# A change to a kernel

A Trainium2 kernel in raw Bass. Each change is traced through the code before it is run; then its result is given, and at the end why.

## The inputs

From the reference program:

~~~python
kernel_name = 'mk_adj_ffn_d1_adj_r2_ca9358'
_drawn_inputs = setup_inputs
def setup_inputs(seed: int=0):
    np.random.seed(seed)
    _w = jnp.asarray
    def _rec_inputs():
        import jax
        import jax.numpy as jnp
        _gk = jax.random.key(seed)
        x = -0.0002928 + 1 * jax.random.normal(jax.random.fold_in(_gk, 1), (64, 128, 128), jnp.float32)
        _w = (1.0 + jnp.arange(128, dtype=jnp.float32)) ** (-0.5)
        _w = _w / _w.mean()
        _pij = jnp.clip(0.015625 * _w[:, None] * _w[None, :], 0.0, 1.0)
        _a = jax.random.uniform(jax.random.fold_in(_gk, 2), (64, 128, 128)) < _pij
        _af = _a.astype(jnp.float32)
        adj = _af
        return (x, adj)
    x, adj = _rec_inputs()
    def _L0_gnn_setup():
        import jax, jax.numpy as jnp
        import numpy as np
        ALPHA = 0.2
        NEG = -9000000000000000.0
        key = jax.random.key(seed)
        k1, k2, k3, k4 = jax.random.split(key, 4)
        B, N, F_in, F_out = (8, 1024, 128, 128)
        x = jax.random.normal(k1, (B, N, F_in), dtype=jnp.float32)
        adj = (jax.random.uniform(k2, (B, N, N)) < 0.05).astype(jnp.float32)
        W = jax.random.normal(k3, (F_in, F_out), jnp.float32) * (1.414 * np.sqrt(2.0 / (F_in + F_out)))
        a = jax.random.normal(k4, (2 * F_out, 1), jnp.float32) * (1.414 * np.sqrt(2.0 / (2 * F_out + 1)))
        return {'input': x, 'adj': adj, 'W': W, 'a': a}
    _L0_gnn_all = _L0_gnn_setup()
    _L0_gnn_in = {k: v for k, v in _L0_gnn_all.items() if k in ('W', 'a')}
    del _L0_gnn_all
    def _L0_ffn_setup():
        import jax, jax.numpy as jnp
        import numpy as np
        TOP_K = 2
        key = jax.random.key(seed)
        ks = jax.random.split(key, 4)
        B, L, D, H, E = (8, 2048, 128, 512, 8)
        s = 0.02
        return {'x': jax.random.normal(ks[0], (B, L, D), jnp.float32), 'Wg': jax.random.normal(ks[1], (D, E), jnp.float32) * s, 'bg': jnp.zeros((E,), jnp.float32), 'W1': jax.random.normal(ks[2], (E, D, H), jnp.float32) * s, 'b1': jnp.zeros((E, H), jnp.float32), 'W2': jax.random.normal(ks[3], (E, H, D), jnp.float32) * s, 'b2': jnp.zeros((E, D), jnp.float32)}
    _L0_ffn_all = _L0_ffn_setup()
    _L0_ffn_in = {k: v for k, v in _L0_ffn_all.items() if k in ('Wg', 'bg', 'W1', 'b1', 'W2', 'b2')}
    del _L0_ffn_all
    return {'x': x, 'adj': adj, 'L0_gnn_W': _L0_gnn_in['W'], 'L0_gnn_a': _L0_gnn_in['a'], 'L0_ffn_Wg': _L0_ffn_in['Wg'], 'L0_ffn_bg': _L0_ffn_in['bg'], 'L0_ffn_W1': _L0_ffn_in['W1'], 'L0_ffn_b1': _L0_ffn_in['b1'], 'L0_ffn_W2': _L0_ffn_in['W2'], 'L0_ffn_b2': _L0_ffn_in['b2']}
def setup_inputs(seed=0):
    import zlib
    import numpy as np
    out = dict(_drawn_inputs(seed))
    spreads = {'L0_ffn_bg': (0.0, 0.1), 'L0_ffn_b1': (0.0, 0.595), 'L0_ffn_b2': (0.0, 0.1)}
    factors = {}
    for name, (base, spread) in spreads.items():
        noise = np.random.default_rng([zlib.crc32(name.encode()), seed]).standard_normal(out[name].shape)
        drawn = base * np.exp(spread * noise) if base else spread * noise
        out[name] = jnp.asarray(drawn.astype(out[name].dtype))
    for name, factor in factors.items():
        out[name] = (out[name] * factor).astype(out[name].dtype)
    return out
~~~

## The kernel

This version passes the check below. Parts that the changes do not touch are left out, as marked.

~~~python
from contextlib import ExitStack
import concourse.bass as bass
from concourse import mybir
ALU = mybir.AluOpType
ACT = mybir.ActivationFunctionType
AX = mybir.AxisListType
# ... lines 7 to 12 stand in the diff
EPS = 1e-5
LOW = -3.0e38
def gat_moe(nc, x, adj, W, a, Wg, bg, W1, b1, W2, b2, out):
    B, N, D = x.shape
    E, _, H = W1.shape
    T = B * N
    G = 4
    NB = B // G
    C = H // P
    K = 2
    TILES = RUN = 4
    QUAD = RUN * P
# ... lines 25 to 34 stand in the diff
    EXTRA = -(-(SORTED + SPARE * QUAD) // (BLANKS * P)) * BLANKS * P
# ... lines 36 to 41 stand in the diff
    adj_dram = adj.rearrange("(b g) n d -> b n g d", g=G)
    out_dram = out.rearrange("(b g) n d -> b n g d", g=G)
    with ExitStack() as ctx:
        def sb(name, shape, dt=F32):
            return ctx.enter_context(nc.sbuf_tensor(name, shape, dt))
        def sem(name):
            return ctx.enter_context(nc.semaphore(name))
# ... lines 49 to 56 stand in the diff
        lower = sb("lower", [P, P])
        w_gat_s = sb("w_gat_s", [P, D + 1])
        w_gat = w_gat_s[:, 0:D]
# ... lines 60 to 70 left out
        x_all = sb("x_all", [P, B, D])
        mask = sb("mask", [P, 2, G, N])
# ... lines 73 to 78 left out
        att = sb("att", [P, G, N])
# ... lines 80 to 100 left out
        att_a = sb("att_a", [P, G])
        att_b = sb("att_b", [P, G])
        SLOTS = 8
        pay = sb("pay", [P, SLOTS, G, ROW])
        logits = sb("logits", [P, B, E])
        MOST = 4 * G
        rev = sb("rev", [P, E])
        rev_i = sb("rev_i", [P, E], I32)
        work = sb("work", [P, 2, MOST, E])
        first = sb("first", [P, K, MOST])
        key = sb("key", [P, K, MOST])
        chosen = sb("chosen", [P, MOST, E])
        low_key = sb("low_key", [P, 2, MOST])
# ... lines 114 to 121 stand in the diff
        runs_i = sb("runs_i", [P, 2, PAIRS], I32)
        runs_end = sb("runs_end", [P, PAIRS])
        runs = sb("runs", [P, 2, PAIRS, 2])
        offset = sb("offset", [P, PAIRS])
        def per_pair(t, m):
            return t[:, 0:PAIRS * (m + 1)].rearrange("p (b g) -> p b g", g=m + 1)
        row_i = sb("row_i", [P, B], I32)
        token_i = sb("token_i", [P, B], I32)
        token = sb("token", [P, B])
        gap = sb("gap", [P, B])
# ... lines 132 to 145 stand in the diff
        place_i = sb("place_i", [P, NR], I32)
# ... lines 147 to 162 stand in the diff
        expert_i = sb("expert_i", [P, NR], I32)
        LOADS = 5
# ... lines 165 to 170 stand in the diff
        y_sb = sb("y_sb", [P, YS, TILES, D])
        XS = 8
        x_in = [sem(f"x_in{i}") for i in range(XS)]
        adj_in = [sem(f"adj_in{i}") for i in range(RING)]
        const_in, bias_in = sem("const_in"), sem("bias_in")
        w_in = [sem(f"w_in{i}") for i in range(WR)]
        w_out = [sem(f"w_out{i}") for i in range(WR)]
        w1_here = [sem(f"w1_here{i}") for i in range(WS)]
# ... lines 179 to 185 stand in the diff
        stats_made, mv_made, stats2_made, mv2_made = sem("stats_made"), sem("mv_made"), sem("stats2_made"), sem("mv2_made")
        log_made, guess_made, newton_step, back_made = sem("log_made"), sem("guess_made"), sem("newton_step"), sem("back_made")
        normed, normed2 = sem("normed"), sem("normed2")
        xT_done, xT_copied = sem("xT_done"), sem("xT_copied")
        h_done, h_copied = sem("h_done"), sem("h_copied")
        mask_made, counted = sem("mask_made"), sem("counted")
        soft_step, soft_exp, att_done = sem("soft_step"), sem("soft_exp"), sem("att_done")
        aT_done, aT_copied = sem("aT_done"), sem("aT_copied")
# ... lines 194 to 196 left out
        route, scanned, seated, runs_made, placed = sem("route"), sem("scanned"), sem("seated"), sem("runs_made"), sem("placed")
        token_set = sem("token_set")
        sent = [sem(f"sent{i}") for i in range(SLOTS)]
        pairs_spread, experts_known, runs_known = sem("pairs_spread"), sem("experts_known"), sem("runs_known")
        gap_exp, gates_made = sem("gap_exp"), sem("gates_made")
        xg_in = [sem(f"xg_in{i}") for i in range(LOADS)]
        dest_step, dest_made = sem("dest_step"), sem("dest_made")
        gT_done, gT_high, gT_low = sem("gT_done"), sem("gT_high"), sem("gT_low")
# ... lines 205 to 211 stand in the diff
        STEPS = NB + 6
        def wait(eng, semaphore, value):
            if value > 0:
                eng.wait_ge(semaphore, value)
        def flat(ap):
            return ap.rearrange("p g d -> p (g d)")
        def some(t, j):
            return t[:, j * G:(j + 1) * G, :]
# ... lines 220 to 225 left out
        def used(slot):
            return len(range(slot, NB, SLOTS))
# ... lines 228 to 231 left out
        def _(sp):
# ... lines 233 to 237 left out
            for t in range(NB):
# ... lines 239 to 243 left out
                if 0 <= e < E:
                    wait(sp, w_low, e - WR + 1)
                    sp.dma_start(w_raw[:, e % WR], W1[e]).then_inc(w_in[e % WR], 16)
                e = t - 5
                if 0 <= e < E:
                    sp.wait_ge(w_low, e + 1)
                    sp.dma_start(w_dram[e], w_parts[:, e % WR].bitcast(F32)).then_inc(w_out[e % WR], 16)
# ... lines 251 to 262 stand in the diff
                sp.dma_start(w1_now[:, i % WS].rearrange("p k h -> p (k h)").bitcast(F32),
                             w_dram[bass.ds(whose, 1)].rearrange("o p k h -> (o p) (k h)")).then_inc(w1_here[i % WS], 16)
                wait(sp, out_done, (i - WS + 1) * C)
                sp.dma_start(w2_now[:, i % WS].rearrange("p (c d) -> p c d", d=D),
                             W2[bass.ds(whose, 1)].rearrange("o (c p) d -> p (o c) d", p=P)).then_inc(w2_here[i % WS], 16)
# ... lines 268 to 275 stand in the diff
                sp.wait_ge(both_added, j + 1)
                if j + AHEAD < NB:
                    fetch(j + AHEAD)
                wait(sp, out_sent[j % AHEAD], j // AHEAD * 16)
# ... lines 280 to 283 left out
        def _(pool):
            pool.memset(ident[:], 0.0).then_inc(made, 1)
            pool.wait_ge(made, 1)
            pool.affine_select(out=ident[:], in_=ident[:], compare_op=ALU.not_equal, fill=1.0, base=0,
                               pattern=[[-1, P]], channel_multiplier=1).then_inc(ident_made, 1)
            pool.memset(eps[:], EPS)
            pool.memset(ones[:], 1.0)
# ... lines 291 to 297 stand in the diff
            pool.memset(lower[:], 1.0).then_inc(made, 1)
            pool.wait_ge(made, 2)
# ... lines 300 to 332 stand in the diff
                    pool.tensor_tensor(w_parts[:, e % WR, 1], w_raw[:, e % WR], w_parts[:, e % WR, 0].bitcast(F32), ALU.subtract
                                       ).then_inc(w_low, 1)
                if 0 <= t - 4 < NB:
                    j = t - 4
# ... lines 337 to 370 stand in the diff
                pool.wait_ge(y_copied, i + 1)
                for t in range(TILES):
                    pool.indirect_dma_start(
                        y_dram, bass.IndirectOffsetOnAxis(ap=dest[:, i % DESTS, t:t + 1], axis=0),
                        y_sb[:, i % YS, t, :], None).then_inc(scattered[i % YS], 16)
# ... lines 376 to 382 stand in the diff
            act.wait_ge(wT_done, 1)
            act.activation(w_gatT[:], bank[0][:, 0:P], ACT.Copy).then_inc(wT_copied, 1)
            act.wait_ge(ws_done, 1)
            act.activation(w_gat_s[:, D:D + 1], bank[1][:, 0:1], ACT.Copy).then_inc(ws_copied, 1)
# ... lines 387 to 390 left out
            for t in range(STEPS):
                def has(k):
                    return 0 <= t - k < NB
# ... lines 394 to 406 left out
                if has(1):
                    j = t - 1
                    act.wait_ge(back_made, t)
                    wait(act, xT_done, j - 1)
                    for g in range(G):
# ... lines 412 to 417 stand in the diff
                    wait(act, elu_made, j)
                    act.activation(flat(exp_u), bank[5 + j % 2][:], ACT.Exp).then_inc(u_exp, 1)
# ... lines 420 to 424 left out
                if has(4):
# ... lines 426 to 428 left out
                    for g in range(G):
                        last = act.activation(pay[:, j % SLOTS, g, 0:D], x_all[:, j * G + g, :], ACT.Identity,
                                              bias=back[:, (t - 1) % 2, 1, g:g + 1], scale=rstd[:, (t - 1) % 2, 1, g:g + 1])
# ... lines 432 to 447 left out
                if 0 <= e < E:
                    wait(act, w_out[e % WR], 16 * (e // WR))
                    act.wait_ge(w_in[e % WR], 16 * (e // WR) + 16)
                    act.activation(w_parts[:, e % WR, 0], w_raw[:, e % WR], ACT.Copy).then_inc(w_high, 1)
                if has(4):
                    j = t - 4
# ... lines 454 to 462 stand in the diff
                wait(act, pre_done, (q - 1) * C)
                act.activation(xT_hi[:, q % 2], bank[0][:], ACT.Copy).then_inc(gT_high, 1)
# ... lines 465 to 470 stand in the diff
                    act.wait_ge(pre_done, i * C + c + 1)
                    wait(act, out_done, (i - 2) * C + c + 1)
                    act.activation(act_h[:, i % 2, c], bank[1 + c][:], ACT.Gelu, bias=column(b1_cols, which_expert, c)
# ... lines 474 to 484 stand in the diff
        def _(dve):
            dve.wait_ge(const_in, 80)
            dve.tensor_tensor(a_sum[:], a_both[:, 0:1], a_both[:, 1:2], ALU.add).then_inc(a_summed, 1)
            dve.wait_ge(tables_made, 1)
            done = [0]
            def link(instruction):
                done[0] += 1
                instruction.then_inc(route, 1)
                dve.wait_ge(route, done[0])
            def choose(n):
                start, end = GROUPS[n]
                m = (end - start) * G
                graphs = slice(start * G, end * G)
                rev_all = rev[:].unsqueeze(1).to_broadcast([P, m, E])
                def over_experts(ap):
                    return ap.unsqueeze(2).to_broadcast([P, m, E])
                member = per_pair(member_s, m)
                source = logits[:, graphs]
                for k in range(K):
                    link(dve.tensor_reduce(first[:, k, 0:m], source, AX.X, ALU.max))
                    link(dve.tensor_tensor(work[:, 0, 0:m], source, over_experts(first[:, k, 0:m]), ALU.is_ge))
                    link(dve.tensor_tensor(work[:, 0, 0:m], work[:, 0, 0:m], rev_all, ALU.mult))
                    link(dve.tensor_reduce(key[:, k, 0:m], work[:, 0, 0:m], AX.X, ALU.max))
                    if k == 0:
                        link(dve.tensor_tensor(chosen[:, 0:m], over_experts(key[:, k, 0:m]), rev_all, ALU.is_equal))
                        link(dve.scalar_tensor_tensor(work[:, 1, 0:m], chosen[:, 0:m], LOW, logits[:, graphs],
                                                      ALU.mult, ALU.add))
                        source = work[:, 1, 0:m]
                dve.tensor_tensor(low_key[:, 0, 0:m], key[:, 0, 0:m], key[:, 1, 0:m], ALU.min)
                link(dve.tensor_tensor(low_key[:, 1, 0:m], key[:, 0, 0:m], key[:, 1, 0:m], ALU.max))
                link(dve.scalar_tensor_tensor(code[:, 0:m], low_key[:, 0, 0:m], float(E), low_key[:, 1, 0:m], ALU.mult, ALU.add))
                if m < MOST:
                    link(dve.memset(member[:, :, 0:1].rearrange("p b o -> p (b o)"), 0.0))
                link(dve.tensor_tensor(member[:, :, 1:m + 1], code[:, 0:m].unsqueeze(1).to_broadcast([P, PAIRS, m]),
                                       codes[:].unsqueeze(2).to_broadcast([P, PAIRS, m]), ALU.is_equal))
# ... lines 520 to 526 stand in the diff
                seats = bank[7][:, 0:PAIRS * m].rearrange("p (b g) -> p b g", g=m)
                totals = bank[7][:, PAIRS * m:PAIRS * m + PAIRS]
                lens, starts = runs[:, n % 2, :, 0], runs[:, n % 2, :, 1]
                picked = [picked_s[:, k, 0:PAIRS * m].rearrange("p (b g) -> p b g", g=m) for k in range(2)]
                dve.wait_ge(seated, n + 1)
                wait(dve, pairs_spread, n - 1)
                link(dve.tensor_scalar(runs_i[:, 0], totals, float(RUN - 1), None, ALU.add))
                link(dve.tensor_scalar(runs_i[:, 1], runs_i[:, 0], 2, None, ALU.logical_shift_right))
                link(dve.tensor_copy(lens, runs_i[:, 1]))
                link(dve.tensor_tensor_scan(runs_end[:], ones[:, 0:PAIRS], lens, float(GROUP_START[n] // RUN), ALU.mult, ALU.add))
                dve.tensor_tensor(starts, runs_end[:], lens, ALU.subtract).then_inc(runs_made, 1)
                dve.wait_ge(runs_made, n + 1)
                link(dve.tensor_scalar(offset[:], starts, float(RUN), None, ALU.mult))
                link(dve.tensor_tensor(picked[0], seats, offset[:].unsqueeze(2).to_broadcast([P, PAIRS, m]), ALU.add))
                link(dve.tensor_tensor(picked[1], picked[0], per_pair(member_s, m)[:, :, 1:m + 1], ALU.mult))
                link(dve.tensor_reduce(row[:, 0:m], picked[1].rearrange("p b g -> p g b"), AX.X, ALU.add))
                dve.tensor_copy(row_i[:, graphs], row[:, 0:m])
                dve.tensor_tensor(gap[:, graphs], first[:, 1, 0:m], first[:, 0, 0:m], ALU.subtract)
                s = start % SLOTS
                dve.wait_ge(token_set, end)
                dve.tensor_scalar(pay[:, s:s + end - start, :, SECOND], key[:, 1, 0:m].rearrange("p (s g) -> p s g", g=G),
                                  -1.0, float(E), ALU.mult, ALU.add).then_inc(placed, 1)
            newton_steps = 0
            for t in range(STEPS):
                def has(k):
                    return 0 <= t - k < NB
                j0, j2, j3, j5 = t, t - 2, t - 3, t - 5
                if has(2):
                    e2 = j2 % 2
# ... lines 556 to 621 left out
                if has(2):
                    dve.wait_ge(soft_step, j2 * SOFT + HEAD + 4)
                    dve.reciprocal(w[3], w[2]).then_inc(soft_step, 1)
# ... lines 625 to 644 stand in the diff
                                             ).then_inc(elu_made, 1)
                if has(0):
                    dve.wait_ge(adj_in[j0 % RING], j0 // RING * 16 + 16)
                    wait(dve, att_done, j0 - 1)
# ... lines 649 to 669 left out
                    last.then_inc(mv2_made, 1)
                if has(0):
# ... lines 672 to 714 stand in the diff
                wait(dve, pre_done, (q - 1) * C)
                dve.tensor_tensor(xT_lo[:, q % 2], bank[0][:], xT_hi[:, q % 2].bitcast(F32), ALU.subtract).then_inc(gT_low, 1)
# ... lines 717 to 731 stand in the diff
                    of_expert = dve.snap(regs[q % 8], min_val=0, max_val=E - 1)
                    dve.wait_ge(out_done, (q + 1) * C)
                    wait(dve, y_done, q - 1)
                    dve.tensor_scalar(yT[:, q % 2], bank[5 + q % 2][:], b2_cols[:, bass.ds(of_expert, 1)], None, ALU.add
                                      ).then_inc(yT_copied, 1)
# ... lines 737 to 752 stand in the diff
        @block.tensor
        def _(pe):
# ... lines 755 to 763 left out
            for t in range(STEPS):
                def has(k):
                    return 0 <= t - k < NB
# ... lines 767 to 811 left out
                if n is not None:
                    m = (GROUPS[n][1] - GROUPS[n][0]) * G
# ... lines 814 to 824 stand in the diff
                for t in range(TILES):
                    last = pe.transpose(bank[0][:, t * P:(t + 1) * P], xg[:, q % LOADS, t, 0:D], ident[:])
# ... lines 827 to 873 left out
    shape = inputs['x'].shape
# ... lines 875 to 878 left out
~~~

## The check

Each version is built for the chip and then run in the instruction-level simulator with its race detector on. The run must end, and the outputs must be finite and agree with the reference within bounds. A version can fail by a data race, a semaphore race, a deadlock, NaN or inf, wrong values, a read of memory that it has not written, or a refusal by the build. The simulator fills memory that was never written with NaN and refuses most reads of bytes that still belong to an earlier tile.

## Change 1, to the kernel above

~~~diff
--- before.py
+++ after.py
@@ -7,6 +7,7 @@
 F32 = mybir.dt.float32
 F32R = mybir.dt.float32r
 I32 = mybir.dt.int32
+BF16 = mybir.dt.bfloat16
 P = 128
 ALPHA = 0.2
 NEG = -9000000000000000.0
@@ -25,10 +26,13 @@
     PAIRS = E * (E - 1) // 2
     GROUPS = [(0, 4), (4, 8), (8, 12), (12, 14), (14, 16)]
     NG = len(GROUPS)
+    EARLY = 4
     GROUP_ROWS = [(end - start) * G * N + PAIRS * (RUN - 1) for start, end in GROUPS]
     GROUP_START = [sum(GROUP_ROWS[:n]) for n in range(NG)]
     SORTED = sum(GROUP_ROWS)
     NQ = (K * SORTED + E * (QUAD - RUN)) // QUAD
+    NQ1 = (K * GROUPS[EARLY - 1][1] * G * N // RUN - E * (P - 1)) // P // 4 * 4
+    SPAN = 1 << (T // RUN + 2 * PAIRS * NG).bit_length()
     SPARE = NQ - K * T // QUAD + 1
     SEGS = NG * E + 1
     BLANKS = 4
@@ -36,6 +40,8 @@
     LANES = EXTRA // (BLANKS * P)
     ROW = D + 2
     TOKEN, SECOND = D, D + 1
+    NOBODY = float(1 << 20)
+    DUMPS = 4
     assert N == P and D == P and NB % 2 == 0 and H % P == 0 and E * C + E <= P
     assert GROUPS[-1][1] == NB and all(rows % RUN == 0 for rows in GROUP_ROWS)
     x_dram = x.rearrange("(b g) n d -> b n g d", g=G)
@@ -49,8 +55,8 @@
         rows_dram = nc.dram_tensor("rows_dram", (EXTRA, ROW), F32, kind="Internal").ap()
         w_dram = nc.dram_tensor("w_dram", (E, P, 2, H), F32, kind="Internal").ap()
         run_rows = rows_dram.rearrange("(r t) c -> r (t c)", t=RUN)
-        y_dram = nc.dram_tensor("y_dram", (K * (T + EXTRA), D), F32, kind="Internal").ap()
-        y_load = [y_dram[k * (T + EXTRA):k * (T + EXTRA) + T, :].rearrange("(b g n) d -> b n g d", g=G, n=N) for k in range(K)]
+        y_dram = nc.dram_tensor("y_dram", (K * T + DUMPS * QUAD, D), F32, kind="Internal").ap()
+        y_load = y_dram[0:K * T, :].rearrange("(b n r) d -> b n (r d)", n=N, r=G * K)
         bank = [ctx.enter_context(nc.psum_tensor(f"bank{i}", [P, 512], F32)) for i in range(8)]
         ident = sb("ident", [P, P])
         ones = sb("ones", [P, P])
@@ -114,8 +120,10 @@
         code = sb("code", [P, MOST])
         codes = sb("codes", [P, PAIRS])
         codes_i = sb("codes_i", [P, PAIRS], I32)
-        member_s = sb("member", [P, PAIRS * (MOST + 1)])
-        upto_s = sb("upto", [P, PAIRS * (MOST + 1)])
+        member_s = sb("member", [P, PAIRS * (MOST + 1)], BF16)
+        upto_s = sb("upto", [P, PAIRS * (MOST + 1)], BF16)
+        ones_b = sb("ones_b", [P, P], BF16)
+        lower_b = sb("lower_b", [P, P], BF16)
         reset_s = sb("reset", [P, 2, PAIRS * (MOST + 1)])
         picked_s = sb("picked", [P, 2, PAIRS * MOST])
         row = sb("row", [P, MOST])
@@ -132,14 +140,12 @@
         gate = sb("gate", [P, K, B])
         assert LANES * ROW <= 2 * C * QUAD
         blank = act_h[:].rearrange("p i c q -> p (i c q)")[:, 0:LANES * ROW].rearrange("p (t c) -> p t c", c=ROW)
-        blank_i = sb("blank_i", [P, LANES], I32)
         AHEAD = 4
         y_buf = sb("y_buf", [P, K * AHEAD * G * D])
         WR = 2
         w_raw = y_buf[:, 0:WR * H].rearrange("p (r h) -> p r h", r=WR)
         w_parts = y_buf[:, WR * H:3 * WR * H].rearrange("p (r k h) -> p r k h", r=WR, k=2).bitcast(F32R)
-        y_in = [y_buf[:, k * AHEAD * G * D:(k + 1) * AHEAD * G * D].rearrange("p (a g d) -> p a g d", a=AHEAD, g=G)
-                for k in range(K)]
+        y_in = y_buf[:].rearrange("p (a g k d) -> p a g k d", a=AHEAD, g=G, k=K)
         NR = -(-NQ // 4) * 4
         quad_i = sb("quad_i", [P, NR], I32)
         quad = sb("quad", [P, NR])
@@ -147,16 +153,20 @@
         place_f = sb("place_f", [P, NR])
         seg = sb("seg", [P, E, SEGS, 2])
         seg_len, seg_run = (seg[:, :, :, k].rearrange("p e s -> p (e s)") for k in range(2))
-        seg_end = sb("seg_end", [P, E * SEGS])
-        always = sb("always", [P, E * SEGS])
+        seg_end = sb("seg_end", [P, E, SEGS])
+        inside = sb("inside", [P, E, SEGS])
         seg_shift = sb("seg_shift", [P, E * SEGS])
         seg_step = sb("seg_step", [P, E * SEGS])
-        quads = sb("quads", [P, 3, E])
+        span_i = sb("span_i", [P, E], I32)
+        span = sb("span", [P, E])
+        quads = sb("quads", [P, 6, E])
         quads_i = sb("quads_i", [P, 2, E], I32)
+        taken = sb("taken", [P, E + 1])
+        PIECES = [(0, 4), (4, 8)] + [(q, q + 1) for q in range(8, NQ)]
         MANY = 4
-        PIECES = [(q, min(q + MANY, NQ)) for q in range(0, NQ, MANY)]
         past = sb("past", [P, MANY, E * SEGS - 1])
-        past_expert = sb("past_expert", [P, NR, E - 1])
+        past_expert = sb("past_expert", [P, NR, E])
+        place = sb("place", [P, NR])
         run_f = sb("run_f", [P, NR])
         run_i = sb("run_i", [P, NR], I32)
         expert = sb("expert", [P, NR])
@@ -165,6 +175,8 @@
         xg = sb("xg", [P, LOADS, TILES, ROW])
         which = sb("which", [P, 2, TILES])
         DESTS = 8
+        dump_i = sb("dump_i", [P, DUMPS * TILES], I32)
+        dump = sb("dump", [P, DUMPS, TILES])
         dest = sb("dest", [P, DESTS, TILES], I32)
         yT = sb("yT", [P, 2, QUAD])
         YS = 4
@@ -179,7 +191,7 @@
         w2_here = [sem(f"w2_here{i}") for i in range(WS)]
         made, ident_made, tables_made, bias_done, bias_copied = (
             sem("made"), sem("ident_made"), sem("tables_made"), sem("bias_done"), sem("bias_copied"))
-        blank_step, blank_out = sem("blank_step"), sem("blank_out")
+        planned, blank_made, blank_out = sem("planned"), sem("blank_made"), sem("blank_out")
         a_summed, wT_done, wT_copied, ws_done, ws_copied = (
             sem("a_summed"), sem("wT_done"), sem("wT_copied"), sem("ws_done"), sem("ws_copied"))
         w_high, w_low = sem("w_high"), sem("w_low")
@@ -205,7 +217,7 @@
         pre_done, gelu_done, out_done = sem("pre_done"), sem("gelu_done"), sem("out_done")
         yT_copied, y_done, y_copied = sem("yT_copied"), sem("y_done"), sem("y_copied")
         scattered = [sem(f"scattered{i}") for i in range(YS)]
-        y_rows_in = [[sem(f"y{k}_in{i}") for i in range(AHEAD)] for k in range(K)]
+        y_rows_in = [sem(f"y_rows_in{i}") for i in range(AHEAD)]
         y1_gated, first_added, both_added = sem("y1_gated"), sem("first_added"), sem("both_added")
         out_sent = [sem(f"out_sent{i}") for i in range(AHEAD)]
         HEAD, SOFT = 3, 10
@@ -251,12 +263,12 @@
                 if t == 0:
                     sp.dma_start(b_rows[0:E * C, :], b1.rearrange("e (c p) -> (e c) p", p=P)).then_inc(bias_in, 16)
                     sp.dma_start(b_rows[E * C:E * C + E, :], b2).then_inc(bias_in, 16)
-            sp.wait_ge(experts_known, 1)
             of_expert = [sp.alloc_register(f"weights_of{i}") for i in range(4)]
             for r in range(WR):
                 sp.wait_ge(w_out[r], 16 * E // WR)
             for i in range(NQ):
                 if i % 4 == 0:
+                    sp.wait_ge(experts_known, 1 if i < NQ1 else 2)
                     sp.load(of_expert[0:4], expert_i[0:1, i:i + 4])
                 whose = sp.snap(of_expert[i % 4], min_val=0, max_val=E - 1)
                 wait(sp, pre_done, (i - WS + 1) * C)
@@ -268,8 +280,7 @@
             for s in range(YS):
                 sp.wait_ge(scattered[s], 16 * TILES * len(range(s, NQ, YS)))
             def fetch(j):
-                for k in range(K):
-                    sp.dma_start(y_in[k][:, j % AHEAD], y_load[k][j]).then_inc(y_rows_in[k][j % AHEAD], 16)
+                sp.dma_start(y_in[:, j % AHEAD].rearrange("p g k d -> p (g k d)"), y_load[j]).then_inc(y_rows_in[j % AHEAD], 16)
             for j in range(AHEAD):
                 fetch(j)
             for j in range(NB):
@@ -291,7 +302,7 @@
             pool.memset(reset_s[:], 1.0)
             pool.memset(member_s[:], 0.0)
             pool.iota(rev_i[:], pattern=[[-1, E]], base=E, channel_multiplier=0)
-            pool.iota(token_i[:], pattern=[[P, B]], base=0, channel_multiplier=1)
+            pool.iota(token_i[:], pattern=[[K * G * N, NB], [K, G]], base=0, channel_multiplier=K * G)
             for h in range(1, E):
                 pool.iota(codes_i[:, h * (h - 1) // 2:h * (h - 1) // 2 + h], pattern=[[-1, h]], base=E * (E - h) + E,
                           channel_multiplier=0)
@@ -300,33 +311,52 @@
             pool.affine_select(out=lower[:], in_=lower[:], compare_op=ALU.is_ge, fill=0.0, base=-1,
                                pattern=[[1, P]], channel_multiplier=-1)
             for which_reset, m in enumerate((MOST, MOST // 2)):
-                pool.memset(per_pair(reset_s[:, which_reset], m)[:, :, 0:1].rearrange("p b o -> p (b o)"), 0.0)
-            for dst, src in ((rev[:], rev_i[:]), (token[:], token_i[:]), (codes[:], codes_i[:])):
+                last = pool.memset(per_pair(reset_s[:, which_reset], m)[:, :, 0:1].rearrange("p b o -> p (b o)"), 0.0)
+            last.then_inc(made, 1)
+            pool.wait_ge(made, 3)
+            for dst, src in ((rev[:], rev_i[:]), (token[:], token_i[:]), (codes[:], codes_i[:]), (ones_b[:], ones[:]), (lower_b[:], lower[:])):
                 last = pool.tensor_copy(dst, src)
             last.then_inc(tables_made, 1)
-            pool.memset(blank[:], 0.0)
-            pool.iota(blank_i[:], pattern=[[1, LANES]], base=T, channel_multiplier=LANES).then_inc(blank_step, 1)
-            pool.wait_ge(blank_step, 1)
-            pool.memset(blank[:, :, SECOND:SECOND + 1].rearrange("p t c -> p (t c)"), -1.0)
-            pool.tensor_copy(blank[:, :, TOKEN], blank_i[:]).then_inc(blank_step, 1)
+            pool.memset(blank[:, :, 0:D], 0.0)
+            pool.memset(blank[:, :, SECOND], -1.0)
+            pool.memset(blank[:, :, TOKEN], NOBODY).then_inc(blank_made, 1)
             blanks = rows_dram.rearrange("(n p t) c -> n p (t c)", n=BLANKS, p=P)
-            for n in range(BLANKS):
-                pool.wait_ge(blank_step, n + 2)
-                pool.dma_start(blanks[n], blank.rearrange("p t c -> p (t c)")).then_inc(blank_out, 16)
-                pool.wait_ge(blank_out, 16 * n + 16)
-                if n < BLANKS - 1:
-                    pool.tensor_scalar(blank[:, :, TOKEN], blank[:, :, TOKEN], float(P * LANES), None, ALU.add
-                                       ).then_inc(blank_step, 1)
-            pool.memset(always[:], 1.0)
+            pool.memset(inside[:, :, 1:SEGS], 1.0)
+            pool.memset(inside[:, :, 0:1].rearrange("p e s -> p (e s)"), 0.0)
+            pool.memset(taken[:], 0.0)
+            pool.iota(span_i[:], pattern=[[SPAN, E]], base=0, channel_multiplier=0)
             pool.iota(quad_i[:], pattern=[[1, NR]], base=0, channel_multiplier=0)
+            pool.iota(dump_i[:], pattern=[[QUAD, DUMPS], [1, TILES]], base=K * T, channel_multiplier=TILES)
             pool.iota(place_i[:], pattern=[[P, NR]], base=0, channel_multiplier=1)
             pool.memset(seg[:, :, 0:SEGS - 1, :].rearrange("p e s k -> p e (s k)"), 0.0)
             pool.memset(seg[:, :, SEGS - 1:SEGS, 1:2].rearrange("p e s k -> p (e s k)"), float(SORTED // RUN)).then_inc(made, 1)
-            pool.wait_ge(made, 3)
-            for dst, src in ((quad[:], quad_i[:]), (place_f[:], place_i[:])):
+            pool.wait_ge(made, 4)
+            for dst, src in ((quad[:], quad_i[:]), (place_f[:], place_i[:]), (span[:], span_i[:]),
+                             (dump[:].rearrange("p m t -> p (m t)"), dump_i[:])):
                 last = pool.tensor_copy(dst, src)
             last.then_inc(tables_made, 1)
+            def send(n):
+                start, end = GROUPS[n]
+                pool.wait_ge(runs_made, n + 1)
+                wait(pool, planned, 1 if n >= EARLY else 0)
+                for h in range(1, E):
+                    b = h * (h - 1) // 2
+                    pool.tensor_copy(seg[:, h, n * E:n * E + h, :], runs[:, n % 2, b:b + h, :])
+                    last = pool.tensor_copy(seg[:, 0:h, n * E + h, :], runs[:, n % 2, b:b + h, :])
+                last.then_inc(pairs_spread, 1)
+                pool.wait_ge(placed, n + 1)
+                pool.wait_ge(normed2, end)
+                pool.wait_ge(token_set, end)
+                pool.wait_ge(blank_out, 16 * BLANKS)
+                for j in range(start, end):
+                    for g in range(G):
+                        pool.indirect_dma_start(
+                            rows_dram, bass.IndirectOffsetOnAxis(ap=row_i[:, j * G + g:j * G + g + 1], axis=0),
+                            pay[:, j % SLOTS, g, :], None).then_inc(sent[j % SLOTS], 16)
             for t in range(STEPS):
+                if t < BLANKS:
+                    pool.wait_ge(blank_made, 1)
+                    pool.dma_start(blanks[t], blank.rearrange("p t c -> p (t c)")).then_inc(blank_out, 16)
                 e = t - 2
                 if 0 <= e < E:
                     pool.wait_ge(w_high, e + 1)
@@ -337,34 +367,25 @@
                     wait(pool, sent[j % SLOTS], 16 * G * (j // SLOTS))
                     pool.tensor_copy(pay[:, j % SLOTS, :, TOKEN], token[:, j * G:(j + 1) * G]).then_inc(token_set, 1)
                 n = group_ending(t - 6)
-                if n is not None:
-                    start, end = GROUPS[n]
-                    pool.wait_ge(runs_made, n + 1)
-                    for h in range(1, E):
-                        b = h * (h - 1) // 2
-                        pool.tensor_copy(seg[:, h, n * E:n * E + h, :], runs[:, n % 2, b:b + h, :])
-                        last = pool.tensor_copy(seg[:, 0:h, n * E + h, :], runs[:, n % 2, b:b + h, :])
-                    last.then_inc(pairs_spread, 1)
-                    pool.wait_ge(placed, n + 1)
-                    pool.wait_ge(normed2, end)
-                    pool.wait_ge(token_set, end)
-                    for j in range(start, end):
-                        for g in range(G):
-                            pool.indirect_dma_start(
-                                rows_dram, bass.IndirectOffsetOnAxis(ap=row_i[:, j * G + g:j * G + g + 1], axis=0),
-                                pay[:, j % SLOTS, g, :], None).then_inc(sent[j % SLOTS], 16)
+                if n is not None and n < EARLY:
+                    send(n)
             for s in range(SLOTS):
-                pool.wait_ge(sent[s], 16 * G * used(s))
+                wait(pool, sent[s], 16 * G * len(range(s, GROUPS[EARLY - 1][1], SLOTS)))
             def gather(q):
                 s = q % LOADS
-                pool.wait_ge(runs_known, q // MANY + 1)
+                pool.wait_ge(runs_known, next(n for n, (_, end) in enumerate(PIECES) if q < end) + 1)
                 wait(pool, gT_done, q - LOADS + 1)
                 wait(pool, dest_made, q - LOADS + 1)
                 pool.indirect_dma_start(xg[:, s].rearrange("p t c -> p (t c)"), None, run_rows,
                                         bass.IndirectOffsetOnAxis(ap=run_i[:, q:q + 1], axis=0)).then_inc(xg_in[s], 16)
             for q in range(LOADS):
                 gather(q)
+            for n in range(EARLY, NG):
+                send(n)
             for i in range(NQ):
+                if i + LOADS - 1 == NQ1:
+                    for s in range(SLOTS):
+                        pool.wait_ge(sent[s], 16 * G * used(s))
                 if i >= 1 and i + LOADS - 1 < NQ:
                     gather(i + LOADS - 1)
                 pool.wait_ge(dest_made, i + 1)
@@ -376,7 +397,7 @@
             for j in range(NB):
                 pool.wait_ge(first_added, j + 1)
                 pool.wait_ge(y1_gated, j + 1)
-                pool.tensor_tensor(some(x_all, j), some(x_all, j), y_in[1][:, j % AHEAD], ALU.add).then_inc(both_added, 1)
+                pool.tensor_tensor(some(x_all, j), some(x_all, j), y_in[:, j % AHEAD, :, 1], ALU.add).then_inc(both_added, 1)
         @block.scalar
         def _(act):
             act.preload_act_table_set("natural_log_exp_and_others")
@@ -412,6 +433,14 @@
                         last = act.activation(xn[:, j % 2, g, :], x_all[:, j * G + g, :], ACT.Identity,
                                               bias=back[:, j % 2, 0, g:g + 1], scale=rstd[:, j % 2, 0, g:g + 1])
                     last.then_inc(normed, 1)
+                if has(2):
+                    j = t - 2
+                    act.wait_ge(soft_step, j * SOFT + SOFT)
+                    wait(act, aT_done, j)
+                    for g in range(G):
+                        last = act.activation(att[:, g, :], mask[:, j % 2, g, :], ACT.Identity, bias=att_b[:, g:g + 1],
+                                              scale=att_a[:, g:g + 1])
+                    last.then_inc(att_done, 1)
                 if has(3):
                     j = t - 3
                     act.wait_ge(u_done, j + 1)
@@ -454,9 +483,6 @@
                     act.wait_ge(x2T_done, j + 1)
                     wait(act, logit_done, j)
                     act.activation(flat(xn2T), bank[2][:], ACT.Copy).then_inc(x2T_copied, 1)
-            act.wait_ge(placed, len(GROUPS))
-            act.activation(gap[:], gap[:], ACT.Exp).then_inc(gap_exp, 1)
-            act.wait_ge(experts_known, 1)
             regs = [act.alloc_register(f"bias_of{i}") for i in range(8)]
             def turned_high(q):
                 act.wait_ge(gT_done, q + 1)
@@ -465,6 +491,7 @@
             turned_high(0)
             for i in range(NQ):
                 if i % 4 == 0:
+                    act.wait_ge(experts_known, 1 if i < NQ1 else 2)
                     act.load(regs[i % 8:i % 8 + 4], expert_i[0:1, i:i + 4])
                 which_expert = act.snap(regs[i % 8], min_val=0, max_val=E - 1)
                 for c in range(C):
@@ -474,11 +501,13 @@
                                    ).then_inc(gelu_done, 1)
                     if c == 1 and i + 1 < NQ:
                         turned_high(i + 1)
+            act.wait_ge(placed, NG)
+            act.activation(gap[:], gap[:], ACT.Exp).then_inc(gap_exp, 1)
             act.wait_ge(gates_made, 1)
             for j in range(NB):
-                act.wait_ge(y_rows_in[1][j % AHEAD], j // AHEAD * 16 + 16)
+                act.wait_ge(y_rows_in[j % AHEAD], j // AHEAD * 16 + 16)
                 for g in range(G):
-                    last = act.activation(y_in[1][:, j % AHEAD, g, :], y_in[1][:, j % AHEAD, g, :], ACT.Copy,
+                    last = act.activation(y_in[:, j % AHEAD, g, 1], y_in[:, j % AHEAD, g, 1], ACT.Copy,
                                           bias=-1.0, scale=gate[:, 1, j * G + g:j * G + g + 1])
                 last.then_inc(y1_gated, 1)
         @block.vector
@@ -520,7 +549,7 @@
                 size = PAIRS * (m + 1)
                 dve.tensor_tensor_scan(upto_s[:, 0:size], reset_s[:, 0 if m == MOST else 1, 0:size], member_s[:, 0:size], 0.0,
                                        ALU.mult, ALU.add).then_inc(scanned, 1)
-            def place(n):
+            def seat(n):
                 start, end = GROUPS[n]
                 m = (end - start) * G
                 graphs = slice(start * G, end * G)
@@ -625,20 +654,13 @@
                     dve.wait_ge(soft_step, j2 * SOFT + HEAD + 5)
                     dve.tensor_tensor(att_b[:], expo[:, 1, :], w[3], ALU.mult).then_inc(soft_step, 1)
                     dve.tensor_tensor(att_a[:], w[4], w[3], ALU.mult).then_inc(soft_step, 1)
-                if has(2):
-                    dve.wait_ge(soft_step, j2 * SOFT + SOFT)
-                    wait(dve, aT_done, j2)
-                    for g in range(G):
-                        last = dve.tensor_scalar(att[:, g, :], mask[:, e2, g, :], att_a[:, g:g + 1], att_b[:, g:g + 1],
-                                                 ALU.mult, ALU.add)
-                    last.then_inc(att_done, 1)
                 if has(5):
                     dve.wait_ge(logit_done, j5 + 1)
                     dve.tensor_tensor(some(logits, j5), bank[2][:, 0:G * E].rearrange("p (g e) -> p g e", g=G),
                                       b_gate[:].unsqueeze(1).to_broadcast([P, G, E]), ALU.add).then_inc(logit_copied, 1)
                 n = group_ending(j5 - 1)
-                if n is not None:
-                    place(n)
+                if n is not None and n < NG - 1:
+                    seat(n)
                 if has(3):
                     dve.wait_ge(u_exp, j3 + 1)
                     dve.scalar_tensor_tensor(flat(xe), flat(exp_u), 1.0, flat(some(x_all, j3)), ALU.min, ALU.add
@@ -672,43 +694,71 @@
                     dve.wait_ge(counted, 2 * j0 + 2)
                     dve.tensor_scalar(alone[:, j0 % 2], edges[:, j0 % 2, ::-1, :], 0.0, None, ALU.is_equal)
                 n = group_ending(j5)
-                if n is not None:
+                if n is not None and n < NG - 1:
                     dve.wait_ge(logit_copied, j5 + 1)
                     choose(n)
-            dve.wait_ge(tables_made, 2)
-            dve.wait_ge(pairs_spread, NG)
-            link(dve.tensor_reduce(quads[:, 0, :], seg[:, :, 0:SEGS - 1, 0], AX.X, ALU.add))
-            link(dve.tensor_scalar(quads_i[:, 0, :], quads[:, 0, :], float(P - 1), None, ALU.add))
-            link(dve.tensor_scalar(quads_i[:, 1, :], quads_i[:, 0, :], 7, None, ALU.logical_shift_right))
-            link(dve.tensor_copy(quads[:, 1, :], quads_i[:, 1, :]))
-            link(dve.scalar_tensor_tensor(seg[:, :, SEGS - 1, 0], quads[:, 1, :], float(P), quads[:, 0, :], ALU.mult, ALU.subtract))
-            link(dve.tensor_tensor_scan(quads[:, 2, :], ones[:, 0:E], quads[:, 1, :], 0.0, ALU.mult, ALU.add))
-            link(dve.tensor_tensor(past_expert[:], quad[:].unsqueeze(2).to_broadcast([P, NR, E - 1]),
-                                   quads[:, 2, 0:E - 1].unsqueeze(1).to_broadcast([P, NR, E - 1]), ALU.is_ge))
-            link(dve.tensor_reduce(expert[:], past_expert[:], AX.X, ALU.add))
-            dve.tensor_copy(expert_i[:], expert[:]).then_inc(experts_known, 1)
-            last = E * SEGS - 1
-            link(dve.tensor_tensor_scan(seg_end[:], always[:], seg_len, 0.0, ALU.mult, ALU.add))
-            link(dve.tensor_tensor(seg_shift[:], seg_run, seg_end[:], ALU.subtract))
-            link(dve.tensor_tensor(seg_shift[:], seg_shift[:], seg_len, ALU.add))
-            link(dve.tensor_tensor(seg_step[:, 0:last], seg_shift[:, 1:last + 1], seg_shift[:, 0:last], ALU.subtract))
+            def plan(start, end):
+                part = start // NQ1
+                number = end - start
+                shape = [P, number, E]
+                total, have, left, upto_left, step, before = (quads[:, k, :] for k in range(6))
+                beyond = past_expert[:, 0:number]
+                dve.wait_ge(pairs_spread, EARLY if part == 0 else NG)
+                if part == 1:
+                    link(dve.tensor_tensor(before, left, upto_left, ALU.subtract))
+                    link(dve.tensor_scalar(before, before, float(NQ1), 0.0, ALU.add, ALU.max))
+                    link(dve.tensor_tensor(taken[:, 0:E], before, left, ALU.min))
+                link(dve.tensor_reduce(total, seg[:, :, 0:SEGS - 1, 0], AX.X, ALU.add))
+                link(dve.tensor_scalar(seg[:, :, SEGS - 1, 0], total, -1.0, float(SPAN), ALU.mult, ALU.add))
+                link(dve.tensor_scalar(quads_i[:, 0, :], total, float(0 if part == 0 else P - 1), None, ALU.add))
+                link(dve.tensor_scalar(quads_i[:, 1, :], quads_i[:, 0, :], 7, None, ALU.logical_shift_right))
+                link(dve.tensor_copy(have, quads_i[:, 1, :]))
+                if part == 1:
+                    link(dve.scalar_tensor_tensor(before, have, float(P), total, ALU.mult, ALU.subtract))
+                    link(dve.tensor_tensor_scan(step, ones[:, 0:E], before, float(SORTED // RUN), ALU.mult, ALU.add))
+                    link(dve.tensor_tensor(seg[:, :, SEGS - 1, 1], step, before, ALU.subtract))
+                link(dve.tensor_tensor(left, have, taken[:, 0:E], ALU.subtract))
+                link(dve.tensor_tensor_scan(upto_left, ones[:, 0:E], left, 0.0, ALU.mult, ALU.add))
+                link(dve.tensor_tensor(beyond, quad[:, 0:number].unsqueeze(2).to_broadcast(shape),
+                                       upto_left.unsqueeze(1).to_broadcast(shape), ALU.is_ge))
+                link(dve.tensor_reduce(expert[:, start:end], beyond, AX.X, ALU.add))
+                link(dve.tensor_scalar(expert[:, start:end], expert[:, start:end], float(E - 1), None, ALU.min))
+                dve.tensor_copy(expert_i[:, start:end], expert[:, start:end]).then_inc(experts_known, 1)
+                link(dve.tensor_tensor(step, taken[:, 1:E + 1], taken[:, 0:E], ALU.subtract))
+                link(dve.tensor_tensor(step, step, left, ALU.subtract))
+                link(dve.tensor_scalar(step, step, float(P), float(SPAN), ALU.mult, ALU.add))
+                link(dve.tensor_tensor(beyond, beyond, step.unsqueeze(1).to_broadcast(shape), ALU.mult))
+                link(dve.tensor_reduce(place[:, start:end], beyond[:, :, 0:E - 1], AX.X, ALU.add))
+                link(dve.tensor_tensor(place[:, start:end], place[:, start:end], place_f[:, 0:number], ALU.add))
+                link(dve.scalar_tensor_tensor(place[:, start:end], taken[:, 0:1].to_broadcast([P, number]), float(P),
+                                              place[:, start:end], ALU.mult, ALU.add))
+                link(dve.tensor_tensor_scan(seg_end[:].rearrange(every), inside[:].rearrange(every), seg_len, 0.0,
+                                            ALU.mult, ALU.add))
+                link(dve.tensor_tensor(seg_end[:], seg_end[:], span[:].unsqueeze(2).to_broadcast([P, E, SEGS]), ALU.add))
+                link(dve.tensor_tensor(seg_shift[:], seg_run, seg_end[:].rearrange(every), ALU.subtract))
+                link(dve.tensor_tensor(seg_shift[:], seg_shift[:], seg_len, ALU.add))
+                dve.tensor_tensor(seg_step[:, 0:last], seg_shift[:, 1:last + 1], seg_shift[:, 0:last], ALU.subtract
+                                  ).then_inc(planned, 1)
+                dve.wait_ge(planned, part + 1)
             def find_runs(n):
                 some_quads = slice(*PIECES[n])
                 many = PIECES[n][1] - PIECES[n][0]
                 shape = [P, many, last]
-                link(dve.tensor_tensor(past[:, 0:many], place_f[:, some_quads].unsqueeze(2).to_broadcast(shape),
-                                       seg_end[:, 0:last].unsqueeze(1).to_broadcast(shape), ALU.is_ge))
+                link(dve.tensor_tensor(past[:, 0:many], place[:, some_quads].unsqueeze(2).to_broadcast(shape),
+                                       seg_end[:].rearrange(every)[:, 0:last].unsqueeze(1).to_broadcast(shape), ALU.is_ge))
                 link(dve.tensor_tensor(past[:, 0:many], past[:, 0:many],
                                        seg_step[:, 0:last].unsqueeze(1).to_broadcast(shape), ALU.mult))
                 link(dve.tensor_reduce(run_f[:, some_quads], past[:, 0:many], AX.X, ALU.add))
-                dve.scalar_tensor_tensor(run_i[:, some_quads], run_f[:, some_quads], seg_shift[:, 0:1], place_f[:, some_quads],
+                dve.scalar_tensor_tensor(run_i[:, some_quads], run_f[:, some_quads], seg_shift[:, 0:1], place[:, some_quads],
                                          ALU.add, ALU.add).then_inc(runs_known, 1)
+            every = "p e s -> p (e s)"
+            last = E * SEGS - 1
+            dve.wait_ge(tables_made, 2)
+            plan(0, NQ1)
             find_runs(0)
-            dve.wait_ge(experts_known, 1)
-            dve.wait_ge(gap_exp, 1)
-            link(dve.tensor_scalar(gate[:, 1, :], gap[:], 1.0, None, ALU.add))
-            link(dve.reciprocal(gate[:, 0, :], gate[:, 1, :]))
-            dve.tensor_tensor(gate[:, 1, :], gap[:], gate[:, 0, :], ALU.mult).then_inc(gates_made, 1)
+            choose(NG - 1)
+            seat(NG - 1)
+            find_runs(1)
             regs = [dve.alloc_register(f"bias2_of{i}") for i in range(8)]
             def turned_low(q):
                 dve.wait_ge(gT_high, q + 1)
@@ -717,15 +767,16 @@
             def find_dest(q):
                 s = q % LOADS
                 dve.wait_ge(xg_in[s], q // LOADS * 16 + 16)
-                dve.tensor_scalar(which[:, q % 2], xg[:, s, :, SECOND], expert[:, q:q + 1], float(T + EXTRA), ALU.is_equal, ALU.mult
-                                  ).then_inc(dest_step, 1)
+                dve.scalar_tensor_tensor(which[:, q % 2], xg[:, s, :, SECOND], expert[:, q:q + 1], xg[:, s, :, TOKEN],
+                                         ALU.is_equal, ALU.add).then_inc(dest_step, 1)
                 dve.wait_ge(dest_step, q + 1)
                 wait(dve, scattered[(q - DESTS) % YS], 16 * TILES * ((q - DESTS) // YS + 1))
-                dve.tensor_tensor(dest[:, q % DESTS], which[:, q % 2], xg[:, s, :, TOKEN], ALU.add).then_inc(dest_made, 1)
+                dve.tensor_tensor(dest[:, q % DESTS], which[:, q % 2], dump[:, q % DUMPS], ALU.min).then_inc(dest_made, 1)
             find_dest(0)
             turned_low(0)
             for i in range(NQ + 2):
                 if i % 4 == 0 and i < NQ:
+                    dve.wait_ge(experts_known, 1 if i < NQ1 else 2)
                     dve.load(regs[i % 8:i % 8 + 4], expert_i[0:1, i:i + 4])
                 q = i - 2
                 if q >= 0:
@@ -737,16 +788,24 @@
                 if i + 1 < NQ:
                     turned_low(i + 1)
                     find_dest(i + 1)
-                if i % 2 == 0 and i // 2 + 1 < len(PIECES):
-                    find_runs(i // 2 + 1)
+                if i == NQ1 - 8:
+                    plan(NQ1, NQ)
+                if i + 8 < NQ1:
+                    find_runs(i + 2)
+                if NQ1 <= i + 7 < NQ:
+                    find_runs(i + 1)
                 if q >= 0:
                     dve.wait_ge(y_done, q + 1)
                     wait(dve, scattered[q % YS], 16 * TILES * (q // YS))
                     dve.tensor_copy(flat(y_sb[:, q % YS]), bank[7][:]).then_inc(y_copied, 1)
+            dve.wait_ge(gap_exp, 1)
+            link(dve.tensor_scalar(gate[:, 1, :], gap[:], 1.0, None, ALU.add))
+            link(dve.reciprocal(gate[:, 0, :], gate[:, 1, :]))
+            dve.tensor_tensor(gate[:, 1, :], gap[:], gate[:, 0, :], ALU.mult).then_inc(gates_made, 1)
             for j in range(NB):
-                dve.wait_ge(y_rows_in[0][j % AHEAD], j // AHEAD * 16 + 16)
+                dve.wait_ge(y_rows_in[j % AHEAD], j // AHEAD * 16 + 16)
                 for g in range(G):
-                    last = dve.scalar_tensor_tensor(x_all[:, j * G + g, :], y_in[0][:, j % AHEAD, g, :],
+                    last = dve.scalar_tensor_tensor(x_all[:, j * G + g, :], y_in[:, j % AHEAD, g, 0],
                                                     gate[:, 0, j * G + g:j * G + g + 1], x_all[:, j * G + g, :],
                                                     ALU.mult, ALU.add)
                 last.then_inc(first_added, 1)
@@ -814,11 +873,10 @@
                     pe.wait_ge(scanned, n + 1)
                     pe.wait_ge(bias_copied, 1)
                     wait(pe, placed, n)
-                    pe.matmul(bank[7][:, 0:PAIRS * m], lower[:], per_pair(member_s, m)[:, :, 1:m + 1], start=True, stop=False)
-                    pe.matmul(bank[7][:, 0:PAIRS * m], ones[:], per_pair(upto_s, m)[:, :, 0:m], start=False, stop=True)
-                    pe.matmul(bank[7][:, PAIRS * m:PAIRS * m + PAIRS], ones[:], per_pair(upto_s, m)[:, :, m], start=True, stop=True
+                    pe.matmul(bank[7][:, 0:PAIRS * m], lower_b[:], per_pair(member_s, m)[:, :, 1:m + 1], start=True, stop=False)
+                    pe.matmul(bank[7][:, 0:PAIRS * m], ones_b[:], per_pair(upto_s, m)[:, :, 0:m], start=False, stop=True)
+                    pe.matmul(bank[7][:, PAIRS * m:PAIRS * m + PAIRS], ones_b[:], per_pair(upto_s, m)[:, :, m], start=True, stop=True
                               ).then_inc(seated, 1)
-            pe.wait_ge(experts_known, 1)
             def turn(q):
                 pe.wait_ge(xg_in[q % LOADS], q // LOADS * 16 + 16)
                 wait(pe, gT_low, q)
~~~

### Trace

1. The hunks, in order.
- Constants: BF16, EARLY=4, NQ1, SPAN, NOBODY, DUMPS.
- `y_dram` shrinks to K*T+DUMPS*QUAD rows; one `y_load` view interleaves g and k.
- member/upto become bf16; `ones_b`, `lower_b` are new; `blank_i` goes; `y_in` becomes one view.
- `seg_end` becomes 3-D; `inside` replaces `always`; new `span`, `taken`, `place`, `dump`; `PIECES` is uneven.
- Semaphores: `planned`, `blank_made`, one `y_rows_in` list.
- SP waits on `experts_known` 1 or 2 and does one fetch per j.
- Pool: new tables, blank DMAs inside the loop, `send(n)`, group 4 sent after the first gathers.
- ACT takes over the `att` scaling; the gap Exp moves to the end.
- DVE: `plan` runs twice, group 4 is deferred, `find_dest` and the gates change.
- PE: bf16 counting matmuls; its `experts_known` wait goes.

2. Constants. GROUP_ROWS are 2132 three times and 1108 twice, so SORTED=8612. NQ=(17224+4064)//512=41 and NR=44. NQ1: 14336//4=3584, minus 1016 is 2568, giving 20. SPAN: 2048+280=2328 has 12 bits, so 4096. SEGS=41 and EXTRA=13824. PIECES has 35 entries: two of four, then quads 8 to 40 singly.

3. Are there always 20 full quads in the first part? The run totals sum to at least 3584 and each expert drops at most 127, so the floors cover at least 2568 runs, more than 20*128. Every q<20 therefore stays inside real runs of groups 0 to 3.

4. Does `place` address the right run? For expert x the sum of `beyond*step` is (taken[x]-taken[0])*128 - upto(x-1)*128 + x*4096. Adding `place_f` and taken[0]*128 gives x*4096 + (taken[x]+q-upto(x-1))*128 + p. `seg_end` restarts at each expert because `inside` is 0 at s=0, then gains x*4096; the last segment has length 4096-total, so ends are monotone. Zero-length segments of group 4 cancel out. In part 1 `taken` is min(max(NQ1-previous upto,0),left), exactly the quads already consumed.

5. Blank runs: part 1 starts expert padding at 2153 plus a running sum. All 41 quads use at most 5248-4096=1152 blank runs; (13824-8612)/4=1303 exist. In bounds.

6. Destinations. `token` is 1024b+8p+2g, and `y_load` reads row b*1024+n*8+(g*2+k). `which` adds 1 when SECOND equals the expert, which selects k=1. A blank gives 1048576 and `min` chooses a dump row, 16384+512m+4p+t, at most 18431 of 18432. Real rows lie below 16384, so `min` keeps them; all values are exact in fp32.
Do quads q and q+4 race on dump rows? Pool's scatter q+4 waits `y_copied`, whose DVE copy waited `scattered[q % YS]` for q. Ordered.

7. Run-search trips. `find_runs(0)` and (1) precede the loop; i=0..11 give pieces 2..13 (quads 8..19); i=12 runs `plan(20,41)`; i=13..33 give pieces 14..34 (quads 20..40). Pool issues gather(20) at i=16, needing `runs_known` 15, supplied at DVE i=13. Nothing circular there.

8. Deadlock around group 4. DVE: plan(0) needs `pairs_spread` 4 from send(3) at t=19. Then choose(4) raises `scanned` 5, PE raises `seated` 5, and seat(4) needs only `pairs_spread` 3 and `token_set` 16. find_runs(1) then releases gather(4), after which Pool reaches send(4), whose `runs_made`, `placed` and `planned` are already raised. plan(1) at i=12 gets `pairs_spread` 5. The chain runs forward.
choose(4) lost its `logit_copied` wait, but later linked DVE instructions and their `route` waits stand between, and the kernel already relies on DVE completion order in `low_key`.

9. rows_dram: gathers 0 to 4 overlap send(4). Group 4 begins at row 7504, a multiple of 4, and first-part gathers end below it. gather(20) follows the waits on every `sent`. Pool writes `seg` for group 4 only after `planned` 1, so plan(0) has finished reading. No shared bytes are found, provided the detector judges indirect rows by their real addresses, as the already concurrent scatters suggest.

10. `att` on ACT. It reads mask and att_a/att_b after soft_step j*10+10. Mask reuse: `wait(dve, att_done, j0 - 1)` covers j0-2. May DVE overwrite att_b for j=15 (t=17) while ACT reads j=14? At t=16 DVE waits u_exp 14, and that Exp stands after att(14) in ACT's FIFO. That line closes it. The `aT_done` wait protects the write of att. ACT's earlier softmax lines are left out, so their place within the step rests on the counts.

11. PE without its wait: turn(0) waits `xg_in`, reached through `runs_known`, raised after DVE's main loop; bank 7 is rewritten by y transposes only after yT, after seat(4) in DVE order. bf16 operands match in all three matmuls and counts up to 16 are exact. Their copies follow `made` 3 and precede `tables_made` 1. The scan writes bf16; the Trainium skill does not say whether a builder objects.

12. Every read written? `expert_i` is now written at 0:20 and 20:41 only, whereas before all 44 columns were written. At i=40 SP, ACT and DVE load `expert_i[0:1, 40:44]`, so columns 41 to 43 come from never-written memory. Are they used? i=40 takes of_expert[0] and regs[0]; q=40 takes regs[0]. The three extra registers are never snapped. The integers reach no address or output, so only a checker that refuses the load itself would stop here.

13. Tail. `y_in` slot reuse waits `both_added`, which follows `first_added` and `y1_gated`; gating writes k=1 while DVE reads k=0, disjoint bytes. The gap Exp follows ACT's loop and DVE waits `gap_exp` after its own, so no cycle arises. SBUF falls by roughly 0.8 KB a partition: two bf16 buffers save 1904 bytes, additions take about 1.1 KB.

14. Weighing. Arithmetic, ordering and waits hold on the printed lines. First-ranked doubt is the load of unwritten `expert_i` columns (G), whose values die unused; second is the bf16 scan (H). The riskiest new access, early gathers beside send(4), is closed by the row split at 7504 and `i + LOADS - 1 == NQ1`. The forecast is a pass, with G as the main alternative.

Verdict before the run: it passes the check (chance of passing: 64 in 100).

### Result

The version read memory that it had not written, or went out of bounds.

~~~text
RuntimeError: Attempt to read data for sbuf tensor expert_i (id: 100) accessed memory that's partially uninitialized
~~~

## Trying a fix

Step 12 found it: `expert_i` has NR = 44 columns, `plan` writes 0:20 and 20:41, and the loads at i = 40 take 40:44, the message's "partially uninitialized" read. The second plan must reach NR; its tables are already that wide, so no separate fill is needed.

~~~diff
--- before.py
+++ after.py
@@ -790,5 +790,5 @@
                     find_dest(i + 1)
                 if i == NQ1 - 8:
-                    plan(NQ1, NQ)
+                    plan(NQ1, NR)
                 if i + 8 < NQ1:
                     find_runs(i + 2)
~~~

The second plan now covers 24 columns, 20:44, and `experts_known` 2 still follows the copy, so the loads on SP, ACT and DVE find all four columns written. `quad`, `place_f`, `past_expert`, `expert` and `place` hold 44 entries, and the clamp keeps the extra experts at 7 or less. No quad above 40 is gathered. The remaining risk is a fault in the tail that the stop hid, since the last quads and the gates had not finished. Chance of passing: 84 in 100.

The patched version passed the check.

The run confirms that writing columns 41 to 43 clears the read, and that nothing later in the program fails the check; the patched version was not run on a chip. The patch cures the fault: the bytes are now written before the loads. It adds no wait and gives up no overlap, only three more columns in the second plan. A fill of `expert_i` in Pool's table block, before `tables_made` reaches 2, is another place.

## Why change 1 failed

The rule is the check's own: a register load of memory that the version has not written fails, whether or not the value is used. Before the change `dve.tensor_copy(expert_i[:], expert[:])` wrote all NR columns and so protected the same loads. By the code a chip would likely be unharmed: only element 0 of the last load is snapped, so the three stray registers reach no address or output (not run).

The trace in hindsight. Step 12 found the exact columns and the exact loads, then dismissed them: "The integers reach no address or output, so only a checker that refuses the load itself would stop here." The check printed above lists "a read of memory that it has not written" as a failure, with no exception for values that go unused. The loads at i=40 do not depend on the order of the engines, so the trace held a certain failure.

Step 14 repeats the error by calling it a "first-ranked doubt" and forecasting a pass. Whether a value is used decides the harm to a chip, not whether this check objects. Setting `expert_i[0:1, i:i + 4]` at i=40 beside `plan(NQ1, NQ)` and the check's sentence would have settled G before the run.

Step 11's open question, a builder objection to the scan writing bf16, is not a fault here: the patched version keeps those lines and passes. The recounted numbers of steps 2, 5, 6 and 7 hold.

To carry over. When a change replaces a whole-buffer write by slices ending at the true count, check every fixed-width read at the last trip against the columns that the slices write; under this check unwritten bytes fail the load even if their values are never used.
